# Convolution-attention hybrid block with layer norms and a top-two expert mixture

A Trainium2 kernel in raw Bass, and a series of changes to it. Each change is traced through the code, then its result is given.

Five engine programs run side by side, ordered only by semaphore increments and waits. In the expert tail the tensor engine spreads the gates of each of the 16 rows of `MOE` over one of six PSUM banks in `GB_BANKS`. The vector engine multiplies twelve rows (`BY_DVE`) by `yt2` into one of six slots of `scaled`; for the four rows of `BY_POOL` the scalar engine first copies the bank to SBUF and GpSimd multiplies. The tensor engine then adds each row's expert product to one of the two `MOE_BANKS`, which `expert_bias` has opened, and counts `moe_done`. The vector engine adds `t2` to each bank, and the sync engine stores `res` in three pieces as `out_done` rises.

## The inputs

The reference program's inputs, by name, type and shape:

~~~text
x: float32 [2, 64, 32, 32]
L0_conv_Wq: float32 [64, 64]
L0_conv_bq: float32 [64]
L0_conv_Wk: float32 [64, 64]
L0_conv_bk: float32 [64]
L0_conv_Wv: float32 [64, 64]
L0_conv_bv: float32 [64]
L0_conv_Wo: float32 [64, 64]
L0_conv_bo: float32 [64]
L0_conv_gn_w: float32 [64]
L0_conv_gn_b: float32 [64]
L1_attn_v_matrix: float32 [4, 8, 1, 64, 64]
L1_attn_q_matrix: float32 [4, 8, 1, 64, 64]
L1_ffn_router_w: float32 [64, 8]
L1_ffn_router_b: float32 [8]
L1_ffn_expert_w: float32 [8, 64, 64]
L1_ffn_expert_b: float32 [8, 64]
~~~

## The kernel

This version passes the check below. Parts that the changes do not touch are left out, as marked.

~~~python
from contextlib import ExitStack
from concourse import mybir
ALU = mybir.AluOpType
ACT = mybir.ActivationFunctionType
AX_X = mybir.AxisListType.X
AX_XY = mybir.AxisListType.XY
AX_XYZ = mybir.AxisListType.XYZ
F32 = mybir.dt.float32
F32R = mybir.dt.float32r
BF16 = mybir.dt.bfloat16
U32 = mybir.dt.uint32
P = 128
B = 2
C = 64
N = 1024
H = 8
DH = C // H
NH = 512
HALVES = N // NH
TT = N // P
QB = 256
QT = QB // P
PP = H // 2
BLOCKS = [(b, pp, qh) for b in range(B) for pp in range(PP) for qh in range(HALVES)]
UNITS = TT * len(BLOCKS)
HT = NH // P
VW = 32
LAYERS = 4
NHEAD = 8
E = 8
SCALE = float(DH) ** -0.5
EPS = 1e-5
PARTS = 3
HG = 4
MAX_ROW = 96
SPLIT = 2
OPERAND_LOADS = 10
COMBOS = SPLIT * SPLIT
HEAD_AT = 64
TOP_ROW = COMBOS * DH
HALF_ROWS = 64
SCORE_ROWS = TOP_ROW + SPLIT
CHUNKS = (("q", 0), ("k", 0), ("k", 1), ("q", 1))
BY_POOL_CHUNK = 3
WARM_COLS = 256
SMALL_BANK = 3
FIRST_IDLE = 30
TOGETHER = 2
RUNS = UNITS // TOGETHER
RUNS_OF = TT // TOGETHER
PAIRS_OF = 2 * TOGETHER
PHASE = 3
VALUES_LAG = 4
MAX_BANKS = 4
ROWS_AHEAD = 3
LEAD = TT + 2
CATCH_UP = (0, 1)
V_TILES = {2: (0, 1), 5: (1, 3), 6: (3, 5), 7: (5, 7), 8: (7, 8)}
FILL = 8
DIRECT = 2
NORM_LAG = 3
NORM_GROUPS = ((0, 5), (5, 10), (10, 13))
TOKEN_RING = 10
NORM_AFTER = 5
LAST = len(BLOCKS) - 1
LATE = LAST - 2
ATTN_T_BANKS = (6, 0, 4)
ST_BANKS = (4, 5, 6)
WIDE_BANKS = (0, 4, 2)
WIDE_SMALL = 6
PV_BANK = 7
P_RING = 8
IN_REST = 10
IN_GATES = 12
PROJ_BANKS = (1, 3, 2)
CEN_BANKS = (0, 2, 4, 5)
QUARTER = N // P // 4
LN1_ORDER = (2, 3, 0, 1)
PIECES = ((0, 4), (4, 6), (6, 8))
YT_BANKS = (6, 7, 0, 1)
GT_BANKS = (2, 5)
GB_BANKS = (3, 4, 0, 1, 5, 2)
MOE_BANKS = (6, 7)
OUT_PIECES = ((0, NH), (NH, NH + QB), (NH + QB, N))
MOE = [(c, b, k) for c in range(2) for k in range(E // 2) for b in range(B)]
BY_POOL = [i for i in range(B, len(MOE) - B) if i % 3 == 2]
BY_DVE = [i for i in range(len(MOE)) if i not in BY_POOL]
SCALED = 6
def conv_attn_hybrid_kernel(nc, x, wqk, sel, wv, wo, cols, bv_row, vt, q_pairs, router, expw, expb, rb_row, consts, cbf, ones, out):
    with ExitStack() as ctx:
        def sb(name, shape, dt=F32):
            return ctx.enter_context(nc.sbuf_tensor(name, shape, dt))
        def sem(name):
            return ctx.enter_context(nc.semaphore(name))
        parts_dram = nc.dram_tensor("parts_scratch", (B, SPLIT, P, N), F32, kind="Internal").ap()
        psum = ctx.enter_context(nc.psum_tensor("psum", [P, 8, 512], F32))
# ... lines 97 to 194 left out
        S = {n: sem(n) for n in names}
# ... lines 196 to 198 left out
        def max_jobs(g):
            start = LEAD + TOGETHER * (g + sum(e < g for e in CATCH_UP))
            return [v for v in range(start, start + TOGETHER * (1 + (g in CATCH_UP))) if v < UNITS]
        def rep_rows(tile, w, i):
            return tile[:, w, HEAD_AT * i:HEAD_AT * i + TOP_ROW].rearrange("p (r d) -> p r d", d=DH)
        def head_weights(w, i):
            return (wqk_sb[:, 0:1, :].rearrange("p o (d v) -> p o d v", d=DH)[:, :, :, w * H + i]
                    .broadcast_to([P, COMBOS, DH]))
        def head_units(w, i):
            return (ident.rearrange("p (o d v) -> p o d v", o=1, d=DH)[:, :, :, w * H + i]
                    .broadcast_to([P, COMBOS, DH]))
        def max_of(v):
            blk, k = divmod(v, TT)
            return blk, k // 2, 1 - k % 2
        def scores_of(g):
            a, b = TOGETHER * g, TOGETHER * g + 1
            return [(a, 0), (b, 0), (a, 1), (b, 1)] if max_jobs(g) else [(a, 0), (a, 1), (b, 0), (b, 1)]
        def ends_phase(p):
            return p % PHASE == PHASE - 1
        def phase_end_from(p):
            return p + (PHASE - 1 - p) % PHASE
        FIRST_WIDE = min(g for g in range(RUNS) if not max_jobs(g))
        WIDE_PAIR = PAIRS_OF * FIRST_WIDE
# ... lines 222 to 230 left out
        def rows_pair(blk):
            return phase_end_from(PAIRS_OF * (RUNS_OF * blk - ROWS_AHEAD) + PAIRS_OF - 1)
        def output_pair(blk):
            return block_done[blk] + 2 * PHASE
# ... lines 235 to 241 left out
        ST_JOBS = [("max_r", 0, 0)]
        for g in range(RUNS):
# ... lines 244 to 248 left out
                    ST_JOBS.append(("unit", TOGETHER * g + i // 2, 0))
            if g == 0:
                ST_JOBS += [("qk", hf, 0) for hf in range(HALVES)]
        st_index = {job: q for q, job in enumerate(ST_JOBS)}
        first_wide = min(n for kind, n, _ in ST_JOBS if kind == "unit")
        wide_at = st_index["unit", first_wide, 0]
        def st_banks(q):
            kind, n, _ = ST_JOBS[q]
            if kind == "unit":
                bank = WIDE_BANKS[(n - first_wide) % len(WIDE_BANKS)]
                return (bank, bank + 1)
            return (ST_BANKS[q % len(ST_BANKS)],)
        def st_before(q):
            return max((p for p in range(q) if set(st_banks(p)) & set(st_banks(q))), default=-1)
        copies_behind = {}
        for blk in range(LATE):
            g, i = divmod(block_done[blk], PAIRS_OF)
            copies_behind[st_index["scores", *scores_of(g)[i]]] = blk
        def divided_at(blk):
            return [(first, end) for first, end in NORM_GROUPS if end - 1 + NORM_LAG == blk]
        def exp_of(u, h):
            return st_index["unit", u, 0] if u >= first_wide else st_index["scores", u, h]
        block = ctx.enter_context(nc.Block())
        @block.sync
        def _(sp):
            sp.dma_start(x_sb[:, 0:NH], x[:, 0:NH]).then_inc(S["in_x0"], 16)
            sp.dma_start(consts_sb[:, 0, :], consts[:, 0:P]).then_inc(S["in_eye"], 16)
            sp.dma_start(cols_sb[:], cols).then_inc(S["in_cols"], 16)
            sp.dma_start(x_sb[:, NH:], x[:, NH:]).then_inc(S["in_x1"], 16)
            sp.dma_start(wv_sb[:], wv).then_inc(S["in_v"], 16)
            sp.dma_start(bv_sb[:], bv_row).then_inc(S["in_bv"], 16)
            sp.dma_start(wqk_sb[:, 1, :], wqk[:, 1, :]).then_inc(S["in_wqk1"], 16)
            def ones_rows(b):
                sp.wait_ge(S["fill_ready"], 1)
                sp.wait_ge(S["padded"], 2 * (b + 1))
                slots = slice(1, PP) if b == 0 else slice(PP, B * PP)
                for i in range(2):
                    at = HEAD_AT * i + TOP_ROW
# ... lines 287 to 289 left out
            def store_parts(b):
                sp.wait_ge(S[f"parts{b}"], HALVES)
                for s in range(SPLIT):
                    sp.dma_start(parts_dram[b, s, :, :], part[s][:, b, :]).then_inc(parts_out[b], 16)
# ... lines 294 to 350 left out
            for n, (first, end) in enumerate(OUT_PIECES):
                sp.wait_ge(S["out_done"], n + 1)
                sp.dma_start(out[:, first:end], res[:, first:end]).then_inc(S["out_written"], 16)
            sp.wait_ge(S["out_written"], 16 * len(OUT_PIECES))
        @block.tensor
        def _(pe):
# ... lines 357 to 377 left out
            def queries_and_keys(b, hf, bank):
                return nc.tensor.matmul(psum[:, bank, :], wqk_sb[:, b, :], x_sb[:, hf * NH:(hf + 1) * NH],
                                        start=True, stop=True)
            def half_queries_and_keys(hf, c):
                return nc.tensor.matmul(psum[:, 4 + hf, c * QB:(c + 1) * QB], wqk_sb[:, 0, :],
                                        x_sb[:, hf * NH + c * QB:hf * NH + (c + 1) * QB], start=True, stop=True,
                                        skip_group_check=True)
            def v_tiles(first, end):
                for t in range(first, end):
                    last = nc.tensor.matmul(psum[:, 6 + t // 4, (t % 4) * P:(t % 4 + 1) * P], x_sb[:, t * P:(t + 1) * P],
                                            wv_sb[:], start=True, stop=True, skip_group_check=True)
                    if t % 4 == 3:
                        last.then_inc(S["v_full"], 1)
# ... lines 391 to 412 left out
            def st_free(job):
                q = st_index[job]
                if st_before(q) >= 0:
                    pe.wait_ge(S["st_done"], st_before(q) + 1)
                return st_banks(q)[0]
# ... lines 418 to 445 left out
            def rows_of_max(blk, bank):
                pe.wait_ge(S["max_split"], blk + 1)
                for t in range(HT):
                    last = nc.tensor.matmul(psum[:, bank, t * P:(t + 1) * P], max_wide[:, t, :], ident_r[:],
                                            start=True, stop=True, skip_group_check=True)
                return last
            def first_rows(blk):
                rows_of_max(blk, st_free(("max_r", blk, 0))).then_inc(S["st_full"], 1)
            def fill(bank, at, start):
                for _ in range(FILL):
                    nc.tensor.matmul(psum[:, bank, at:at + P], idle[:, 0:P], idle[:],
                                     start=start, stop=True, skip_group_check=True)
            def maxima_to_rows(blk):
                pe.wait_ge(S["max_split"], blk + 1)
                bank = st_free(("max_t", blk, 0))
                nc.tensor.transpose(psum[0:SPLIT * 2 * HT, bank, 0:P], max_part[:, blk % 2, :, :, :].rearrange("p h s t -> p (h s t)"),
                                    ident).then_inc(S["st_full"], 1)
            def output_to_tokens(blk, bank):
                pe.wait_ge(S["o_copied"], blk + 1)
                for q in range(QT):
                    last = nc.tensor.transpose(psum[:, bank, q * P:(q + 1) * P],
                                               o_sb[:, blk % 2, q * P:(q + 1) * P], ident)
                return last
# ... lines 469 to 499 left out
            def values_until(n):
                while half_units[0] < n:
                    u, first = divmod(half_units[0], 2)
                    end = 2 if first or half_units[0] + 2 <= n else 1
                    values(u, first, end)
                    half_units[0] += end - first
# ... lines 506 to 513 left out
            def after_pair(p):
                if p in values_goal:
                    values_until(values_goal[p])
                small_work(p)
            def keep_warm(n, bank):
                for _ in range(n):
                    nc.tensor.matmul(psum[:, bank, 0:WARM_COLS], ident_bf, cbf_sb[:, 1:1 + WARM_COLS // P, :],
                                     start=True, stop=True, skip_group_check=True)
            def project(i):
# ... lines 523 to 531 left out
                nc.tensor.matmul(psum[:, PROJ_BANKS[i], 0:(end - first) * P], wo_sb[:],
                                 attn_t[:, first * P:end * P], start=True, stop=True,
                                 skip_group_check=True).then_inc(S["proj_full"], 1)
            for v in range(LEAD):
                if v == 2:
# ... lines 537 to 544 left out
                elif v == 6:
                    pe.wait_ge(S["rep_act"], len(CHUNKS) + 1)
                if v in V_TILES:
                    v_tiles(*V_TILES[v])
# ... lines 549 to 583 left out
            def units(first, end):
                for u in range(first, end):
                    for h in range(2):
                        scores(u, h)
            def late_output(blk):
                if blk == LATE:
                    pe.wait_ge(S["late_row_in"], 2)
                else:
                    pe.wait_ge(S["late_normed"], blk - LATE)
                output_to_tokens(blk, WIDE_SMALL).then_inc(S["late_t_full"], 1)
# ... lines 594 to 624 left out
            def column(bank, left, right, start, stop):
                return nc.tensor.matmul(psum[:, bank, 0:1], left, right, start=start, stop=stop, skip_group_check=True)
            def subtract_mean(i):
                first, end = PIECES[i]
                n = (end - first) * P
                nc.tensor.matmul(psum[:, PROJ_BANKS[i], 0:n], ident, neg_mean[:].broadcast_to([P, n]),
                                 start=False, stop=True, skip_group_check=True).then_inc(S["centred"], 1)
            pe.wait_ge(S["off_avg_ready"], 1)
            for bank in (4, 0):
                column(bank, off_avg, cols_sb[:, 1:2], True, False)
            keep_warm(2, PV_BANK)
            pe.wait_ge(S["mean_ready"], 1)
            column(4, off_avg, mv[:, 0:1], False, True).then_inc(S["off_full"], 1)
            column(0, neg_avg, mv[:, 0:1], False, True).then_inc(S["mean_full"], 1)
            column(5, avg, mv[:, 1:2], True, False)
            pe.wait_ge(S["off_sq_ready"], 1)
            column(5, avg, off_sq[:], False, True).then_inc(S["var_full"], 1)
            pe.wait_ge(S["neg_mean_ready"], 1)
            for i in (1, 2, 0):
# ... lines 644 to 652 left out
            def image(b):
                return slice(b * C, (b + 1) * C)
# ... lines 655 to 660 left out
            def tokens_to_channels(c):
                for t in range(4 * c, 4 * c + 4):
                    last = nc.tensor.transpose(psum[:, PROJ_BANKS[c], (t % 4) * P:(t % 4 + 1) * P], z[:, t, :], ident)
                last.then_inc(S["zt_full"], 1)
            def by_image(bank, left, right):
                for b in range(B):
                    last = nc.tensor.matmul(psum[image(b), bank, 0:C], left[image(b), :], right[image(b), :],
                                            start=True, stop=True, skip_group_check=True)
                return last
            for l in range(LAYERS):
# ... lines 671 to 688 left out
                if l < LAYERS - 1:
                    by_image(6, gram, w_l).then_inc(S["u_full"], 1)
                    by_image(7, w_l, tt_l if l else eye2_sb).then_inc(S["tt_full"], 1)
                    pe.wait_ge(S["u_ready"], l + 1)
                    by_image(5, w_l, u_l).then_inc(S["gram_full"], 1)
# ... lines 694 to 705 left out
            for i in range(4):
                pe.wait_ge(S["t2_ready"], i // 2 + 1 if i < 3 else 3)
                for t in range(QUARTER * i, QUARTER * (i + 1)):
                    last = nc.tensor.matmul(cen2[:, t, 0:P + B * E], t2[:, t * P:(t + 1) * P], cen_rw[:],
                                            start=True, stop=True, skip_group_check=True)
                last.then_inc(S["cen2_full"], 1)
            keep_warm(44, YT_BANKS[3])
            for c in range(2):
# ... lines 714 to 716 left out
                for b in range(B):
# ... lines 718 to 720 left out
                    last.then_inc(S["yt_full"], 1)
            keep_warm(3, GB_BANKS[0])
            pe.wait_ge(S["logits_read"], 1)
            for c in range(2):
                pe.wait_ge(S["gate_split"], c + 1)
                for t in range(TT // 2):
                    last = nc.tensor.transpose(psum[:, GT_BANKS[c], t * P // 2:(t + 1) * P // 2].bitcast(BF16),
                                               gate_part[:, c * TT // 2 + t, :], ident_bf)
                last.then_inc(S["gt_full"], 1)
            pe.wait_ge(S["gt0_ready"], 1)
            pe.wait_ge(S["expb_split"], 1)
            def gate_bank_free(i):
                if i < len(GB_BANKS) and GB_BANKS[i] in YT_BANKS:
                    pe.wait_ge(S["yt_ready"], YT_BANKS.index(GB_BANKS[i]) + 1)
                if i < len(GB_BANKS) and GB_BANKS[i] == GT_BANKS[1]:
                    pe.wait_ge(S["gt1_ready"], 1)
                if i == len(MOE) // 2:
                    pe.wait_ge(S["gt1_ready"], 1)
                r = i - len(GB_BANKS)
                if r in BY_DVE:
                    pe.wait_ge(S["scaled_dve"], BY_DVE.index(r) + 1)
                elif r >= 0:
                    pe.wait_ge(S["gb_copied"], BY_POOL.index(r) + 1)
            def gates_over_rows(i):
                c, b, k = MOE[i]
                rows = slice(b * HALF_ROWS, (b + 1) * HALF_ROWS)
                nc.tensor.matmul(psum[:, GB_BANKS[i % len(GB_BANKS)], :], select[rows, k, :],
                                 gate_t[rows, c * NH:(c + 1) * NH], start=True, stop=True).then_inc(S["gb_full"], 1)
            def expert_bias(c):
                for s in range(3):
                    nc.tensor.matmul(psum[:, MOE_BANKS[c], :], expb_part[:, s, :],
                                     gate_t[:, c * NH:(c + 1) * NH], start=s == 0, stop=False,
                                     skip_group_check=True)
            def experts(first, end):
                for pair in range(first, end, B):
                    for r in range(pair, pair + B):
                        if r in BY_DVE:
                            pe.wait_ge(S["scaled_dve"], BY_DVE.index(r) + 1)
                        else:
                            pe.wait_ge(S["scaled_pool"], BY_POOL.index(r) + 1)
                    for r in range(pair, pair + B):
                        c, b, k = MOE[r]
                        nc.tensor.matmul(psum[b * C:(b + 1) * C, MOE_BANKS[c], :], expw_sb[:, k, :],
                                         scaled[:, r % SCALED, :], start=False, stop=k == E // 2 - 1,
                                         skip_group_check=True).then_inc(S["moe_done"], 1)
            def broadcasts(first, end):
                for pair in range(first, end, B):
                    for i in range(pair, pair + B):
                        gate_bank_free(i)
                    for i in range(pair, pair + B):
                        gates_over_rows(i)
            broadcasts(0, 4)
            expert_bias(0)
            broadcasts(4, 6)
            expert_bias(1)
            experts(0, 2)
            broadcasts(6, 12)
            experts(2, 8)
            broadcasts(12, 16)
            experts(8, 16)
        @block.gpsimd
        def _(pool):
            nc.gpsimd.memset(eye_rep[:], 0.0).then_inc(S["pool_chain"], 1)
            pool.wait_ge(S["pool_chain"], 1)
            nc.gpsimd.memset(v_aug[:, 0:TT // 2, :, :, :], 0.0).then_inc(S["pool_chain"], 1)
            pool.wait_ge(S["in_eye"], 16)
            for i in range(2):
                nc.gpsimd.tensor_copy(rep_rows(eye_rep, 0, i), head_units(0, i)).then_inc(S["eye_rep_ready"], 1)
            nc.gpsimd.tensor_copy(ident_r[:], ident).then_inc(S["ident_r_ready"], 1)
            nc.gpsimd.memset(max_wide[:].bitcast(U32), 0).then_inc(S["ident_r_ready"], 1)
            nc.gpsimd.memset(v_aug[:, TT // 2:, :, :, :], 0.0).then_inc(S["pool_chain"], 1)
            pool.wait_ge(S["pool_chain"], 3)
            pool.wait_ge(S["ident_r_ready"], 2)
            nc.gpsimd.memset(v_aug[:, :, :, :, DH:DH + 1], 1.0).then_inc(S["zeroed_v"], 1)
            pool.wait_ge(S["zeroed_v"], 1)
            def pad(b):
                slots = slice(1, PP) if b == 0 else slice(PP, B * PP)
                for n, op in enumerate((qop, kop)):
                    nc.gpsimd.memset(op[:, slots, :].bitcast(U32), 0).then_inc(S["padded"], 1)
                    pool.wait_ge(S["padded"], 2 * b + n + 1)
            pad(0)
            for hf in range(HALVES):
                at = slice(hf * NH, (hf + 1) * NH)
                pool.wait_ge(S["parts0_in"], 2 * (hf + 1))
                nc.gpsimd.tensor_tensor(part[1][:, 0, at].bitcast(F32R), rest[:, 0, at], part[0][:, 0, at],
                                        ALU.subtract).then_inc(S["parts0"], 1)
            pool.wait_ge(S["rep_act"], len(CHUNKS) + 1)
            nc.gpsimd.tensor_tensor(qop[:, 0, NH:], rep_q1[:], rep_part[:, BY_POOL_CHUNK, :], ALU.add).then_inc(S["rep_pool"], 1)
            chain = [3]
            def link(ins):
                chain[0] += 1
                ins.then_inc(S["pool_chain"], 1)
                pool.wait_ge(S["pool_chain"], chain[0])
# ... lines 814 to 821 left out
            def normalize(blk):
# ... lines 823 to 825 left out
                nc.gpsimd.tensor_tensor(dst.rearrange("p t (h d) -> p t h d", h=2),
                                        o_tok[:, blk % TOKEN_RING, :, 0:DH].rearrange("p (t h) d -> p t h d", h=2),
                                        rden[:, blk % TOKEN_RING, :, :].rearrange("p t (h o) -> p t h o", o=1)
                                        .broadcast_to([P, HT, 2, DH]), ALU.mult).then_inc(S["normed"], 1)
            for blk in range(len(BLOCKS)):
                for first, end in divided_at(blk):
# ... lines 832 to 835 left out
                if blk < DIRECT or blk == LAST:
                    if blk:
                        pool.wait_ge(S["st_full"], st_index["max_r", min(blk, DIRECT) - 1, 0] + 1)
                    value = negmax[:, i, :].rearrange("p (h t o) -> p h t o", h=2, o=1)
                    wide = max_wide[:].rearrange("p t (h a) -> p h t a", h=2)
# ... lines 841 to 852 left out
                if blk == 0:
# ... lines 854 to 856 left out
                    nc.gpsimd.tensor_tensor(v_at, v_at,
                                            bv_sb[:].rearrange("p (o h d) -> p o h d", o=1, d=DH).broadcast_to([P, TT, B * H, DH]),
                                            ALU.add).then_inc(S["v_ready"], 1)
                    pool.wait_ge(S["v_ready"], 1)
                if blk == DIRECT:
# ... lines 862 to 874 left out
                if blk == 11:
                    pool.wait_ge(S["in_eye"], 16)
                    pool.wait_ge(S["in_rest"], 16 * IN_REST)
                    nc.gpsimd.tensor_tensor(off_avg, ident, neg_avg, ALU.add).then_inc(S["off_avg_ready"], 1)
                    pool.wait_ge(S["in_gates"], 16 * IN_GATES)
                    split(expb_sb[:], [expb_part[:, s, :] for s in range(3)], expb_rest[:], "expb_split")
            for n, i in enumerate(BY_POOL):
                c, b, k = MOE[i]
                pool.wait_ge(S["gb_copied"], n + 1)
                if i >= SCALED:
                    pool.wait_ge(S["moe_done"], i - SCALED + 1)
                if n == 0:
                    pool.wait_ge(S["yt_ready"], 4)
                nc.gpsimd.tensor_tensor(scaled[:, i % SCALED, :], gate_copy[:, n % 2, :],
                                        yt2[:, b, c * NH:(c + 1) * NH], ALU.mult).then_inc(S["scaled_pool"], 1)
                pool.wait_ge(S["scaled_pool"], n + 1)
        @block.scalar
        def _(act):
# ... lines 893 to 899 left out
            def first_part(i, first, end):
                what, hf = CHUNKS[i]
                w = int(what == "k")
                nc.scalar.activation(rep_part[:, i, first:end].bitcast(F32R), psum[:, 4 + i, first:end], ACT.Identity,
                                     bias=rep_cols[:, 4 + w:5 + w], scale=rep_cols[:, 2 + w:3 + w]).then_inc(S["rep_act"], 1)
# ... lines 905 to 929 left out
            def copy_output(blk):
# ... lines 931 to 933 left out
                elif blk >= 2:
                    act.wait_ge(S["st_full"], st_index["out_t", blk - 2, 0] + 1)
                nc.scalar.activation(o_sb[:, blk % 2, :], psum[:, PV_BANK, 0:QB], ACT.Copy).then_inc(S["o_copied"], 1)
            for q, (kind, n, h) in enumerate(ST_JOBS):
                act.wait_ge(S["st_full"], q + 1)
# ... lines 939 to 979 left out
            def roots(i, n):
                act.wait_ge(S["var_ready"], i)
                nc.scalar.activation(root[:, 0:n], ssq[:, 0:n], ACT.Abs_reciprocal_sqrt, bias=eps_col[:], scale=1.0 / C).then_inc(S["root_ready"], 1)
# ... lines 983 to 992 left out
            for l in range(LAYERS):
# ... lines 994 to 998 left out
                act.wait_ge(S["tt_full"], l + 1)
                nc.scalar.activation(tt_l[:] if l < LAYERS - 1 else tt_f[:], psum[:, 7, 0:C],
                                     ACT.Copy).then_inc(S["tt_ready"], 1)
                if l < 2:
# ... lines 1003 to 1006 left out
                at = slice(QUARTER * i, QUARTER * (i + 1))
                nc.scalar.activation(sq[:, at, :], cen2[:, at, 0:P], ACT.Square).then_inc(S["sq2_ready"], 1)
            roots(2, TT * B)
            nc.scalar.activation(warm[:, 1:2], warm[:, 0:1], ACT.Exp).then_inc(S["warm"], 1)
            act.wait_ge(S["logits_read"], 1)
            for t in range(TT):
                if t == TT - 3:
                    act.wait_ge(S["delta_ready"], 1)
                    nc.scalar.activation(ed[:], dlt[:], ACT.Exp).then_inc(S["exp2_ready"], 1)
                for b in range(B):
                    nc.scalar.activation(y[:, t, b, :, :],
                                         cen2[:, t:t + 1, b * C:(b + 1) * C].broadcast_to([P, 2, C]), ACT.Copy,
                                         scale=rstd[:, t * B + b:t * B + b + 1]).then_inc(S["y_ready"], 1)
            for i in range(4):
                c, b = divmod(i, 2)
                act.wait_ge(S["yt_full"], i + 1)
                nc.scalar.activation(yt2[:, b, c * NH:(c + 1) * NH], psum[:, YT_BANKS[i], :],
                                     ACT.Copy).then_inc(S["yt_ready"], 1)
            act.wait_ge(S["gt_full"], 2)
            nc.scalar.activation(gate_t[:, NH:], psum[:, GT_BANKS[1], 0:NH // 2].bitcast(BF16),
                                 ACT.Copy).then_inc(S["gt1_ready"], 1)
            for n, i in enumerate(BY_POOL):
                act.wait_ge(S["gb_full"], i + 1)
                if n >= 2:
                    act.wait_ge(S["scaled_pool"], n - 1)
                nc.scalar.activation(gate_copy[:, n % 2, :], psum[:, GB_BANKS[i % len(GB_BANKS)], :],
                                     ACT.Copy).then_inc(S["gb_copied"], 1)
        @block.vector
        def _(dve):
            V = nc.vector
            chain = [0]
            def link(ins):
                chain[0] += 1
                ins.then_inc(S["dve_chain"], 1)
                dve.wait_ge(S["dve_chain"], chain[0])
            V.memset(idle[:].bitcast(U32), 0).then_inc(S["idle_ready"], 1)
            V.memset(warm[:], 0.0).then_inc(S["warm"], 1)
# ... lines 1044 to 1057 left out
            by_row = ident.rearrange("p (i r d) -> p i r d", i=2, d=DH)
            V.tensor_reduce(rep_cols[:, 2:3], by_head[:, :, 2 * DH:4 * DH], AX_XY, ALU.add,
                            negate=True).then_inc(S["marks_ready"], 1)
            V.tensor_reduce(rep_cols[:, 3:4], by_row[:, :, 1:4:2, :], AX_XYZ, ALU.add,
                            negate=True).then_inc(S["marks_ready"], 1)
            dve.wait_ge(S["tops_zero"], 1)
            V.tensor_reduce(tops[:, 1:2], by_head[:, :, TOP_ROW:SCORE_ROWS], AX_XY, ALU.add).then_inc(S["marks_ready"], 1)
            dve.wait_ge(S["marks_ready"], 3)
            dve.wait_ge(S["small_full"], 1)
            V.tensor_tensor(rep_cols[:, 4:5], psum[:, SMALL_BANK, 0:1], rep_cols[:, 2:3], ALU.mult).then_inc(S["rep_cols_ready"], 1)
            V.scalar_tensor_tensor(out=rep_cols[:, 5:6], in0=psum[:, SMALL_BANK, 1:2], scalar=tops[:, 1:2],
                                   in1=rep_cols[:, 3:4], op0=ALU.add, op1=ALU.mult).then_inc(S["rep_cols_ready"], 1)
            V.tensor_tensor(rep_cols[:, 0:2], psum[:, SMALL_BANK, 0:2], tops[:], ALU.add).then_inc(S["rep_cols_ready"], 1)
            dve.wait_ge(S["rep_full"], 1)
            dve.wait_ge(S["rep_cols_ready"], 1)
            V.tensor_scalar(rep_part[:, 0, 0:QB].bitcast(F32R), psum[:, 4, 0:QB], rep_cols[:, 2:3], rep_cols[:, 4:5],
                            ALU.mult, ALU.add).then_inc(S["rep_part_ready"], 1)
            dve.wait_ge(S["rep_cols_ready"], 3)
            dve.wait_ge(S["rep_part_ready"], 1)
            def second_part(i, first, end):
                what, hf = CHUNKS[i]
                w = int(what == "k")
                V.scalar_tensor_tensor(out=(kop if w else qop)[:, 0, hf * NH + first:hf * NH + end],
                                       in0=psum[:, 4 + i, first:end], scalar=rep_cols[:, w:w + 1],
                                       in1=rep_part[:, i, first:end], op0=ALU.add, op1=ALU.add).then_inc(S["rep_dve"], 1)
            second_part(0, 0, QB)
            dve.wait_ge(S["rep_act"], 1)
# ... lines 1085 to 1097 left out
            def both_halves(blk):
                i = blk % 2
                dve.wait_ge(S["slot_free"], HALVES * TT * (blk + 1))
                if blk >= 2:
                    dve.wait_ge(S["max_split"], blk - 1)
                V.tensor_tensor(negmax[:, i, :], half_max[:, i, 0, :], half_max[:, i, 1, :], ALU.min).then_inc(S["maxima_done"], 1)
            for v in range(UNITS):
                blk, t, h = max_of(v)
# ... lines 1106 to 1118 left out
            def late_copy(blk):
                dve.wait_ge(S["pv_done"], TT * (blk + 1))
                dve.wait_ge(S["st_full"], st_index["out_t", blk - 2, 0] + 1)
                V.tensor_copy(o_sb[:, blk % 2, :], psum[:, PV_BANK, 0:QB]).then_inc(S["o_copied"], 1)
            def divided(blk, bank):
                b, pp, qh = BLOCKS[blk]
# ... lines 1125 to 1130 left out
            def late_normalize(blk):
                dve.wait_ge(S["late_t_full"], blk - LATE + 1)
                dve.wait_ge(S["normed"], blk + 1 - TOKEN_RING)
                divided(blk, WIDE_SMALL).then_inc(S["late_normed"], 1)
# ... lines 1135 to 1142 left out
            late_copy(LATE + 1)
            dve.wait_ge(S["rep_full"], len(CHUNKS))
            dve.wait_ge(S["qk_full"], HALVES)
            dve.wait_ge(S["v_full"], 2)
            dve.wait_ge(S["st_full"], st_index["qk", 1, 0] + 1)
            V.tensor_scalar(x_sb[:], x_sb[:], cols_sb[:, 3:4], None, ALU.add).then_inc(S["x_shifted"], 1)
            late_normalize(LATE + 1)
            def copy_channels(i):
                first, end = PIECES[i]
                dve.wait_ge(S["attn_t_full"], i + 1)
                V.tensor_copy(attn_t[:, first * P:end * P],
                              psum[:, ATTN_T_BANKS[i], 0:(end - first) * P]).then_inc(S["attn_t_copied"], 1)
# ... lines 1155 to 1172 left out
            def reciprocal_roots(norm):
                link(V.tensor_scalar(var_eps[:], ssq[:], -0.5 / C, -0.5 * EPS, ALU.mult, ALU.add))
                dve.wait_ge(S["root_ready"], norm + 1)
                link(V.tensor_tensor(newton[:], root[:], root[:], ALU.mult))
                link(V.tensor_tensor(newton[:], newton[:], var_eps[:], ALU.mult))
                return V.scalar_tensor_tensor(out=rstd[:], in0=newton[:], scalar=1.5, in1=root[:], op0=ALU.add, op1=ALU.mult)
            y0, w, h = root[:, 0:1], newton[:, 0:1], newton[:, 1:2]
            dve.wait_ge(S["root_ready"], 1)
            V.scalar_tensor_tensor(out=w, in0=y0, scalar=-0.5, in1=y0, op0=ALU.mult, op1=ALU.mult).then_inc(S["dve_chain"], 1)
            V.tensor_tensor(h, y0, cols_sb[:, 2:3], ALU.mult).then_inc(S["dve_chain"], 1)
            chain[0] += 2
            dve.wait_ge(S["dve_chain"], chain[0] - 1)
# ... lines 1185 to 1187 left out
            for i in LN1_ORDER:
# ... lines 1189 to 1191 left out
                V.scalar_tensor_tensor(out=t1[:, at], in0=psum[:, PROJ_BANKS[piece], at.start - PIECES[piece][0] * P:at.stop - PIECES[piece][0] * P],
                                       scalar=gain[:], in1=x_sb[:, at], op0=ALU.mult, op1=ALU.add).then_inc(S["t1_ready"], 1)
            def token_rstd(norm):
                for n, i in enumerate(LN1_ORDER if norm == 1 else range(4)):
# ... lines 1196 to 1203 left out
            for i in range(4):
                V.tensor_tensor(z[:, QUARTER * i:QUARTER * (i + 1), :].rearrange("p t (b c) -> p t b c", b=B),
                                psum[:, CEN_BANKS[i], 0:QUARTER * P].rearrange("p (t b c) -> p t b c", b=B, c=C),
                                rstd[:, 4 * i:4 * i + 4].rearrange("p (t b o) -> p t b o", b=B, o=1)
                                .broadcast_to([P, QUARTER, B, C]), ALU.mult).then_inc(S["z_ready"], 1)
            dve.wait_ge(S["gram0_full"], 1)
            V.tensor_copy(gram[:], psum[:, 6, 0:C]).then_inc(S["gram_ready"], 1)
            for l in range(LAYERS):
# ... lines 1212 to 1215 left out
                dve.wait_ge(S["m_full"], l + 1)
                V.tensor_scalar(w_l[:], psum[:, 4, 0:C], 1.0 / (N * NHEAD), None, ALU.mult).then_inc(S["w_ready"], 1)
                if l < LAYERS - 1:
                    dve.wait_ge(S["u_full"], l + 1)
# ... lines 1220 to 1222 left out
            for first, size in ((0, NH), (NH, QB), (NH + QB, QB)):
                dve.wait_ge(S["attn2_full"], first // NH + 1)
                V.tensor_tensor(t2[:, first:first + size], psum[:, first // NH, first % NH:first % NH + size],
                                t1[:, first:first + size], ALU.add).then_inc(S["t2_ready"], 1)
            token_rstd(2).then_inc(S["rstd_ready"], 1)
            dve.wait_ge(S["rstd_ready"], 1)
            G8 = TT * B // 2
            def halves(step):
                for c in range(2):
                    dve.wait_ge(S["dve_chain"], chain[0] - 1)
                    chain[0] += 1
                    step(c).then_inc(S["dve_chain"], 1)
            def of(v, c):
                return v[:, c * G8:(c + 1) * G8]
            def over_e(v, c):
                return of(v, c).rearrange("p (a o) -> p a o", o=1).broadcast_to([P, G8, E])
            def over_tokens(v):
                return v[:].rearrange("p (o e) -> p o e", o=1).broadcast_to([P, G8, E])
            dve.wait_ge(S["in_rest"], 16 * IN_REST)
            V.tensor_tensor(lg[:].rearrange("p (t b) e -> p t b e", b=B),
                            cen2[:, :, P:P + B * E].rearrange("p t (b e) -> p t b e", b=B),
                            rstd[:].rearrange("p (t b o) -> p t b o", b=B, o=1).broadcast_to([P, TT, B, E]),
                            ALU.mult).then_inc(S["logits_read"], 1)
            dve.wait_ge(S["logits_read"], 1)
            halves(lambda c: V.tensor_tensor(of(lg, c), of(lg, c), over_tokens(rb_sb), ALU.add))
            def largest_of(logits, largest):
                halves(lambda c: V.tensor_reduce(of(largest, c), of(logits, c), AX_X, ALU.max))
            def weigh_places(logits, largest):
                halves(lambda c: V.tensor_tensor(of(cand, c), of(logits, c), over_e(largest, c), ALU.is_equal))
                halves(lambda c: V.tensor_tensor(of(cand, c), of(cand, c), over_tokens(weight_sb), ALU.mult))
                halves(lambda c: V.tensor_reduce(of(pick, c), of(cand, c), AX_X, ALU.max))
            def one_hot(hot):
                halves(lambda c: V.tensor_tensor(of(hot, c), over_tokens(weight_sb), over_e(pick, c), ALU.is_equal))
# ... lines 1256 to 1258 left out
            halves(lambda c: V.scalar_tensor_tensor(out=of(lg2, c), in0=of(hot1, c), scalar=-3e38, in1=of(lg, c),
                                                    op0=ALU.mult, op1=ALU.add))
            largest_of(lg2, m2)
            dve.wait_ge(S["dve_chain"], chain[0])
            V.tensor_tensor(dlt[:], m2[:], m1[:], ALU.subtract).then_inc(S["delta_ready"], 1)
            weigh_places(lg2, m2)
            dve.wait_ge(S["exp2_ready"], 1)
            V.tensor_scalar(gate1[:], ed[:], 1.0, None, ALU.add).then_inc(S["share_ready"], 1)
            one_hot(hot2)
            dve.wait_ge(S["share_ready"], 1)
            V.reciprocal(gate1[:], gate1[:]).then_inc(S["share_ready"], 1)
            halves(lambda c: V.tensor_tensor(of(hot2, c), of(hot2, c), over_e(ed, c), ALU.mult))
            halves(lambda c: V.tensor_tensor(of(gates, c), of(hot1, c), of(hot2, c), ALU.add))
            dve.wait_ge(S["share_ready"], 2)
            halves(lambda c: V.tensor_tensor(of(gates, c), of(gates, c), over_e(gate1, c), ALU.mult))
            dve.wait_ge(S["gate_zeroed"], 1)
            def by_tile(v, c):
                return of(v, c).rearrange("p (t b) e -> p t b e", b=B)
            def gp(s, c):
                return gate_part[:, c * TT // 2:(c + 1) * TT // 2, :].rearrange("p t (b r) -> p t b r", b=B)[:, :, :, s * E:(s + 1) * E]
            halves(lambda c: V.tensor_copy(gp(0, c), by_tile(gates, c)))
            halves(lambda c: V.tensor_tensor(by_tile(gate_rest, c), by_tile(gates, c), gp(0, c), ALU.subtract))
            halves(lambda c: V.tensor_copy(gp(1, c), by_tile(gate_rest, c)))
            for c in range(2):
                dve.wait_ge(S["dve_chain"], chain[0] - 1 + c)
                V.tensor_tensor(gp(2, c), by_tile(gate_rest, c), gp(1, c), ALU.subtract).then_inc(S["gate_split"], 1)
            dve.wait_ge(S["gt_full"], 1)
            V.tensor_copy(gate_t[:, 0:NH], psum[:, GT_BANKS[0], 0:NH // 2].bitcast(BF16)).then_inc(S["gt0_ready"], 1)
            for n, i in enumerate(BY_DVE):
                c, b, k = MOE[i]
                dve.wait_ge(S["gb_full"], i + 1)
                dve.wait_ge(S["yt_ready"], 2 * c + b + 1)
                if i >= SCALED:
                    dve.wait_ge(S["moe_done"], i - SCALED + 1)
                V.tensor_tensor(scaled[:, i % SCALED, :], psum[:, GB_BANKS[i % len(GB_BANKS)], :],
                                yt2[:, b, c * NH:(c + 1) * NH], ALU.mult).then_inc(S["scaled_dve"], 1)
            dve.wait_ge(S["moe_done"], len(MOE) // 2)
            V.tensor_tensor(res[:, 0:NH], psum[:, MOE_BANKS[0], :], t2[:, 0:NH], ALU.add).then_inc(S["out_done"], 1)
            dve.wait_ge(S["moe_done"], len(MOE))
            for first, end in OUT_PIECES[1:]:
                V.tensor_tensor(res[:, first:end], psum[:, MOE_BANKS[1], first - NH:end - NH], t2[:, first:end],
                                ALU.add).then_inc(S["out_done"], 1)
def kernel(**inputs):
    import numpy as np
    import concourse.bacc as bacc
    from concourse.bass_utils import run_bass_kernel_spmd
    f32 = np.float32
    get = {k.removeprefix("L0_conv_").removeprefix("L1_"): np.asarray(v, f32) for k, v in inputs.items()}
    def diag(a, n=B):
        out = np.zeros((n * a.shape[0], n * a.shape[1]), a.dtype)
        for i in range(n):
            out[i * a.shape[0]:(i + 1) * a.shape[0], i * a.shape[1]:(i + 1) * a.shape[1]] = a
        return out
    x = get["x"].reshape(P, N)
    def by_channel(q, k):
        return np.stack([q, k]).reshape(2, H, DH, -1).transpose(2, 0, 1, 3).reshape(P, -1)
# ... lines 1315 to 1318 left out
    cols = np.stack([by_channel(get["bq"], get["bk"])[:, 0]] + [np.tile(get[n], B) for n in ("bo", "gn_w", "gn_b")], 1)
    bv_row = np.broadcast_to(np.tile(get["bv"], B), (P, P))
    v, q = get["attn_v_matrix"][:, :, 0], get["attn_q_matrix"][:, :, 0]
    by_parity = v.reshape(LAYERS, NHEAD // 2, 2, C, C)
    vt = np.tile(by_parity.transpose(4, 0, 2, 1, 3).reshape(C, LAYERS, 2, NHEAD // 2 * C), (B, 1, 1, 1))
# ... lines 1324 to 1327 left out
    expb[:3 * B * E] = np.tile(diag(get["ffn_expert_b"]), (3, 1))
# ... lines 1329 to 1333 left out
    consts = np.concatenate([eye, centre, -avg, avg, diag(np.ones((C, C), f32)), eye * (N * NHEAD),
                             np.broadcast_to(np.arange(E, 0, -1, dtype=f32), (P, E)), np.tile(np.eye(C, dtype=f32), (B, 1))], 1)
# ... lines 1336 to 1353 left out
    for name, a in dict(x=x, wqk=wqk, sel=take.astype(bf), wv=diag(get["Wv"].T.copy()), wo=diag(get["Wo"].T.copy()), cols=cols, bv_row=bv_row, vt=vt,
# ... lines 1355 to 1358 left out
        args.append(nc.dram_tensor(f"in_{name}", a.shape, mybir.dt.from_np(a.dtype), kind="ExternalInput").ap())
    args.append(nc.dram_tensor("out", (P, N), F32, kind="ExternalOutput").ap())
# ... lines 1361 to 1364 left out
~~~

## The check

Each version is built for the chip and then run in the instruction-level simulator with its race detector on. The run must end, and the outputs must be finite and agree with the reference within bounds. A version can fail by a data race (a PSUM bank conflict among them), a semaphore race, a deadlock, NaN or inf, wrong values, a read of memory that it has not written, or a refusal by the build. The simulator fills memory that was never written with NaN and refuses most reads of bytes that still belong to an earlier tile.

## Change 1, to the kernel above

~~~diff
--- before.py
+++ after.py
@@ -264,6 +264,8 @@
         for blk in range(LATE):
             g, i = divmod(block_done[blk], PAIRS_OF)
             copies_behind[st_index["scores", *scores_of(g)[i]]] = blk
+        def scaled_by_dve(i):
+            return BY_DVE.index(i) + 1 + B
         def divided_at(blk):
             return [(first, end) for first, end in NORM_GROUPS if end - 1 + NORM_LAG == blk]
         def exp_of(u, h):
@@ -738,7 +740,7 @@
                     pe.wait_ge(S["gt1_ready"], 1)
                 r = i - len(GB_BANKS)
                 if r in BY_DVE:
-                    pe.wait_ge(S["scaled_dve"], BY_DVE.index(r) + 1)
+                    pe.wait_ge(S["scaled_dve"], scaled_by_dve(r))
                 elif r >= 0:
                     pe.wait_ge(S["gb_copied"], BY_POOL.index(r) + 1)
             def gates_over_rows(i):
@@ -751,18 +753,27 @@
                     nc.tensor.matmul(psum[:, MOE_BANKS[c], :], expb_part[:, s, :],
                                      gate_t[:, c * NH:(c + 1) * NH], start=s == 0, stop=False,
                                      skip_group_check=True)
+            def experts_of(r, first, end):
+                c, b, k = MOE[r]
+                return nc.tensor.matmul(psum[b * C:(b + 1) * C, MOE_BANKS[c], first:end], expw_sb[:, k, :],
+                                        scaled[:, r % SCALED, first:end], start=False, stop=k == E // 2 - 1,
+                                        skip_group_check=True)
+            def first_experts():
+                for half in range(2):
+                    pe.wait_ge(S["scaled_dve"], B * (half + 1))
+                    for r in range(B):
+                        last = experts_of(r, half * QB, (half + 1) * QB)
+                        if half:
+                            last.then_inc(S["moe_done"], 1)
             def experts(first, end):
                 for pair in range(first, end, B):
                     for r in range(pair, pair + B):
                         if r in BY_DVE:
-                            pe.wait_ge(S["scaled_dve"], BY_DVE.index(r) + 1)
+                            pe.wait_ge(S["scaled_dve"], scaled_by_dve(r))
                         else:
                             pe.wait_ge(S["scaled_pool"], BY_POOL.index(r) + 1)
                     for r in range(pair, pair + B):
-                        c, b, k = MOE[r]
-                        nc.tensor.matmul(psum[b * C:(b + 1) * C, MOE_BANKS[c], :], expw_sb[:, k, :],
-                                         scaled[:, r % SCALED, :], start=False, stop=k == E // 2 - 1,
-                                         skip_group_check=True).then_inc(S["moe_done"], 1)
+                        experts_of(r, 0, NH).then_inc(S["moe_done"], 1)
             def broadcasts(first, end):
                 for pair in range(first, end, B):
                     for i in range(pair, pair + B):
@@ -773,7 +784,7 @@
             expert_bias(0)
             broadcasts(4, 6)
             expert_bias(1)
-            experts(0, 2)
+            first_experts()
             broadcasts(6, 12)
             experts(2, 8)
             broadcasts(12, 16)
@@ -1284,14 +1295,22 @@
                 V.tensor_tensor(gp(2, c), by_tile(gate_rest, c), gp(1, c), ALU.subtract).then_inc(S["gate_split"], 1)
             dve.wait_ge(S["gt_full"], 1)
             V.tensor_copy(gate_t[:, 0:NH], psum[:, GT_BANKS[0], 0:NH // 2].bitcast(BF16)).then_inc(S["gt0_ready"], 1)
-            for n, i in enumerate(BY_DVE):
+            def gated(i, first, end):
+                c, b, k = MOE[i]
+                V.tensor_tensor(scaled[:, i % SCALED, first:end], psum[:, GB_BANKS[i % len(GB_BANKS)], first:end],
+                                yt2[:, b, c * NH + first:c * NH + end], ALU.mult).then_inc(S["scaled_dve"], 1)
+            for half in range(2):
+                for i in range(B):
+                    dve.wait_ge(S["gb_full"], i + 1)
+                    dve.wait_ge(S["yt_ready"], i + 1)
+                    gated(i, half * QB, (half + 1) * QB)
+            for i in BY_DVE[B:]:
                 c, b, k = MOE[i]
                 dve.wait_ge(S["gb_full"], i + 1)
                 dve.wait_ge(S["yt_ready"], 2 * c + b + 1)
                 if i >= SCALED:
                     dve.wait_ge(S["moe_done"], i - SCALED + 1)
-                V.tensor_tensor(scaled[:, i % SCALED, :], psum[:, GB_BANKS[i % len(GB_BANKS)], :],
-                                yt2[:, b, c * NH:(c + 1) * NH], ALU.mult).then_inc(S["scaled_dve"], 1)
+                gated(i, 0, NH)
             dve.wait_ge(S["moe_done"], len(MOE) // 2)
             V.tensor_tensor(res[:, 0:NH], psum[:, MOE_BANKS[0], :], t2[:, 0:NH], ALU.add).then_inc(S["out_done"], 1)
             dve.wait_ge(S["moe_done"], len(MOE))
~~~

The change has the vector engine scale the first two rows in column halves, lets `first_experts` consume each half separately, and shifts later `scaled_dve` targets by `B` through `scaled_by_dve`. Two things are to be checked: whether every `scaled_dve` wait names the count at which its part of `scaled` is written, and whether `moe_done` still counts one fully read row per increment.

The vector engine's increments of `scaled_dve` are 1 and 2 for the left halves of rows 0 and 1, 3 and 4 for their right halves, then 5 to 14 for the ten rows of `BY_DVE[B:]`. `first_experts` waits for 2 before columns 0 to 255 and for 4 before columns 256 to 511. `scaled_by_dve` gives row 3 the target 5 and row 15 the target 14. In `gate_bank_free`, rows 6 and 7 wait for 3 and 4, the second reads of banks 3 and 4. The Trainium skill's PSUM page calls the vector queue strict FIFO, so each target names its own write or last read.

`first_experts` raises `moe_done` only when `half` is 1, once per row, so the count after it is 2. Matmuls complete in program order, so row 0's increment follows both of its half reads, and row 1's likewise. Row 6 waits for `moe_done` 1 before it reuses slot 0, and row 7 for 2 before slot 1. The other 14 rows add one each, which makes 16, the value the last adds wait for.

Verdict: it passes the check.

Result: the version passed the check.

## Change 2, on top of change 1

~~~diff
--- before.py
+++ after.py
@@ -1301,12 +1301,12 @@
                                 yt2[:, b, c * NH + first:c * NH + end], ALU.mult).then_inc(S["scaled_dve"], 1)
             for half in range(2):
                 for i in range(B):
-                    dve.wait_ge(S["gb_full"], i + 1)
+                    dve.wait_ge(S["gb_full"], B * half + i + 1)
                     dve.wait_ge(S["yt_ready"], i + 1)
                     gated(i, half * QB, (half + 1) * QB)
             for i in BY_DVE[B:]:
                 c, b, k = MOE[i]
-                dve.wait_ge(S["gb_full"], i + 1)
+                dve.wait_ge(S["gb_full"], i + 1 + B)
                 dve.wait_ge(S["yt_ready"], 2 * c + b + 1)
                 if i >= SCALED:
                     dve.wait_ge(S["moe_done"], i - SCALED + 1)
~~~

The change raises the vector engine's `gb_full` targets by `B` for the second column halves and for every later row in `BY_DVE`. Two things are to be checked: whether the `broadcasts` that each raised wait needs can issue without a `scaled_dve` or `moe_done` count that comes after that wait, and whether `gb_full` reaches `i + 1 + B` for every row in `BY_DVE[B:]`.

The second halves of rows 0 and 1 now wait for `gb_full` 3 and 4, which `broadcasts(0, 4)` supplies with `r` negative. Row 3 needs 6, from `broadcasts(4, 6)`, again without a count. Row 4 needs 7, whose pair waits for `scaled_dve` 3 and 4, the half multiplies. Rows 6 and 7 need 9 and 10, behind count 5 of row 3. Row 9 needs 12, behind count 6 of row 4. Row 10 needs 13, behind `experts(2, 8)` and its count 8 of row 7. Rows 12 and 13 need 15 and 16, behind count 9 of row 9. Each count is made before the wait that needs it, so these waits pass.

`gates_over_rows` runs once for each of the 16 rows, so `gb_full` ends at 16. The target `i + 1 + B` is 17 for row 14 and 18 for row 15.

The vector engine therefore stops before row 14 with `scaled_dve` at 4 + 8 = 12. In `experts(8, 16)` the tensor engine waits for `scaled_by_dve(14)`, which is 13, and row 14's multiply is what would supply it. The sync engine waits for `out_done` 1, which follows the loop.

Verdict: it deadlocks.

Result: the version deadlocked.

~~~text
DeadlockException: Deadlock detected!
simulate(): machine quiescent with 5 timeline(s) still parked — deadlock:
  Core 0: DVE is stuck at I-4743 (EventSemaphore, just before kernel.py:1300): gb_full (Sem213) is 16 and must be >= 17. Everything found on this core that adds to it has run; PE I-2705 (Matmult, kernel.py:749) is the last in program order.
  Core 0: PE is stuck at I-2719 (EventSemaphore, just before kernel.py:758): scaled_dve (Sem215) is 12 and must be >= 13. DVE I-4744 (TensorTensor, kernel.py:1300) would add 1, but comes 1 instruction after I-4743, where DVE is stuck; 1 more instruction would add to it.
[cut]
~~~

## Change 3, on top of change 1

~~~diff
--- before.py
+++ after.py
@@ -1310,9 +1310,11 @@
                 dve.wait_ge(S["yt_ready"], 2 * c + b + 1)
                 if i >= SCALED:
                     dve.wait_ge(S["moe_done"], i - SCALED + 1)
-                gated(i, 0, NH)
-            dve.wait_ge(S["moe_done"], len(MOE) // 2)
-            V.tensor_tensor(res[:, 0:NH], psum[:, MOE_BANKS[0], :], t2[:, 0:NH], ALU.add).then_inc(S["out_done"], 1)
+                V.tensor_tensor(scaled[:, i % SCALED, :], psum[:, GB_BANKS[i % len(GB_BANKS)], :],
+                                yt2[:, b, c * NH:(c + 1) * NH], ALU.mult).then_inc(S["scaled_dve"], 1)
+                if i == BY_DVE[-3]:
+                    dve.wait_ge(S["moe_done"], len(MOE) // 2)
+                    V.tensor_tensor(res[:, 0:NH], psum[:, MOE_BANKS[0], :], t2[:, 0:NH], ALU.add).then_inc(S["out_done"], 1)
             dve.wait_ge(S["moe_done"], len(MOE))
             for first, end in OUT_PIECES[1:]:
                 V.tensor_tensor(res[:, first:end], psum[:, MOE_BANKS[1], first - NH:end - NH], t2[:, first:end],
~~~

The change writes the later rows' multiply out in place of `gated(i, 0, NH)` and moves the add into `res[:, 0:NH]` to just after row `BY_DVE[-3]`. Two things are to be checked: whether `MOE_BANKS[0]` holds its complete sums when `moe_done` reaches `len(MOE) // 2`, and whether `moe_done` can reach that count before the last two rows in `BY_DVE` are scaled.

Rows 0 to 7 of `MOE` are the rows with `c` equal to 0, and no other row adds to bank 6, `MOE_BANKS[0]`. `first_experts` raises `moe_done` to 2 and `experts(2, 8)` raises it to 8 with row 7. `expert_bias(0)` is issued earlier, and the Trainium skill's PSUM page states that matmuls complete in program order. At 8 the bank holds its bias and all eight products. Rows 8 to 15 write bank 7 and `GB_BANKS` has no 6, so nothing writes bank 6 while the vector engine reads it.

`BY_DVE[-3]` is 13, so rows 14 and 15 are scaled after the add. `experts(2, 8)` needs at most `scaled_by_dve(7)`, which is 8, and `scaled_pool` 2. The `broadcasts(6, 12)` in front of it needs at most `scaled_dve` 6 and `gb_copied` 2. Row 13 is increment 12, so none of this depends on rows 14 and 15. Row 13 itself already waits for `i - SCALED + 1`, which is 8, so the moved wait finds its value present. The written-out multiply still adds one per row, which with the four half multiplies makes `scaled_dve` 14 in all, and `res[:, 0:NH]` still supplies `out_done` 1.

Verdict: it passes the check.

Result: the version passed the check.

## Change 4, on top of change 3

~~~diff
--- before.py
+++ after.py
@@ -740,7 +740,7 @@
                     pe.wait_ge(S["gt1_ready"], 1)
                 r = i - len(GB_BANKS)
                 if r in BY_DVE:
-                    pe.wait_ge(S["scaled_dve"], scaled_by_dve(r))
+                    pe.wait_ge(S["scaled_dve"], BY_DVE.index(r) + 1)
                 elif r >= 0:
                     pe.wait_ge(S["gb_copied"], BY_POOL.index(r) + 1)
             def gates_over_rows(i):
@@ -1295,16 +1295,7 @@
                 V.tensor_tensor(gp(2, c), by_tile(gate_rest, c), gp(1, c), ALU.subtract).then_inc(S["gate_split"], 1)
             dve.wait_ge(S["gt_full"], 1)
             V.tensor_copy(gate_t[:, 0:NH], psum[:, GT_BANKS[0], 0:NH // 2].bitcast(BF16)).then_inc(S["gt0_ready"], 1)
-            def gated(i, first, end):
-                c, b, k = MOE[i]
-                V.tensor_tensor(scaled[:, i % SCALED, first:end], psum[:, GB_BANKS[i % len(GB_BANKS)], first:end],
-                                yt2[:, b, c * NH + first:c * NH + end], ALU.mult).then_inc(S["scaled_dve"], 1)
-            for half in range(2):
-                for i in range(B):
-                    dve.wait_ge(S["gb_full"], i + 1)
-                    dve.wait_ge(S["yt_ready"], i + 1)
-                    gated(i, half * QB, (half + 1) * QB)
-            for i in BY_DVE[B:]:
+            for n, i in enumerate(BY_DVE):
                 c, b, k = MOE[i]
                 dve.wait_ge(S["gb_full"], i + 1)
                 dve.wait_ge(S["yt_ready"], 2 * c + b + 1)
~~~

The change returns the vector engine to one full-width multiply per row in `BY_DVE` and `gate_bank_free` to unshifted `scaled_dve` targets, leaving `first_experts`, `scaled_by_dve` and its use in `experts` as they are. Two things are to be checked: whether the `scaled_dve` waits in `first_experts` cover the columns of `scaled` it reads, and whether `scaled_dve` reaches every target that `experts` takes from `scaled_by_dve`.

The vector engine now writes rows 0, 1, 3 and 4 at full width as increments 1 to 4 of `scaled_dve`. `first_experts` waits for 2 before it reads columns 0 to 255 of rows 0 and 1, and by then all 512 columns are there. Its wait for 4 asks for rows 3 and 4, which need `gb_full` 4 and 5, issued by `broadcasts(0, 4)` and `broadcasts(4, 6)` in front of it, and `yt_ready` values that rows 0 and 1 have already waited for. That place holds.

`BY_DVE` has 12 rows, so `scaled_dve` ends at 12. `scaled_by_dve` still adds `B`, so `experts` waits for each row of `BY_DVE` two multiplies late. Up to row 13 this passes: row 7 waits for 8, which is row 10 and needs `moe_done` 5, already given by rows 0 to 5; row 13 waits for 12, which is row 15 and needs `moe_done` 10.

Row 14 has index 10 and target 13, which no multiply supplies. The tensor engine stops there with `moe_done` at 14. The vector engine has left its loop and waits for `moe_done` 16. The sync engine waits for `out_done` 2, which follows that wait.

Verdict: it deadlocks.

Result: the version deadlocked.

~~~text
DeadlockException: Deadlock detected!
simulate(): machine quiescent with 7 timeline(s) still parked — deadlock:
  Core 0: PE is stuck at I-2719 (EventSemaphore, just before kernel.py:758): scaled_dve (Sem215) is 12 and must be >= 13. Everything found on this core that adds to it has run; DVE I-4744 (TensorTensor, kernel.py:1304) is the last in program order.
  Core 0: ACT is stuck at I-4754 (EventSemaphore, just after kernel.py:1043): barrier_Pool_Activation_PE_DVE_SP_release (Sem97) is 0 and must be >= 1. PL I-4763 (EventSemaphore) would add 4, but comes 1 instruction after I-4762, where PL is stuck.
[cut]
~~~
